# A change to a kernel

A Trainium2 kernel in Tile. Each change is traced through the code before it is run; then its result is given, and at the end why.

## The inputs

From the reference program:

~~~python
kernel_name = 'mk_xattn_seq_d2_seqx_r2_f949a3'
~~~

The reference program's inputs, by name, type and shape:

~~~text
x: float32 [8, 100, 640]
ctx_2048: float32 [8, 722, 1024]
fside_S_0: float32 [100]
L0_xattn_Wq: float32 [640, 640]
L0_xattn_Wk: float32 [640, 1024]
L0_xattn_Wv: float32 [640, 1024]
L0_xattn_Wk_ip: float32 [640, 1024]
L0_xattn_Wv_ip: float32 [640, 1024]
L0_xattn_Wo: float32 [640, 640]
L0_xattn_bo: float32 [640]
L1_xattn_Wq: float32 [640, 640]
L1_xattn_Wk: float32 [1024, 640]
L1_xattn_Wv: float32 [1024, 640]
L1_xattn_Wk_ip: float32 [1024, 640]
L1_xattn_Wv_ip: float32 [1024, 640]
L1_xattn_Wout: float32 [640, 640]
L1_xattn_bout: float32 [640]
~~~

## The kernel

This version passes the check below. Parts that the changes do not touch are left out, as marked.

~~~python
import math
from contextlib import ExitStack
import concourse.bass as bass
import concourse.tile as tile
from concourse import mybir
from concourse.masks import make_identity
from concourse._compat import with_exitstack
F32 = mybir.dt.float32
AF = mybir.ActivationFunctionType
ALU = mybir.AluOpType
AX = mybir.AxisListType
P = 128
B = 8
S = 100
C = 640
CC = 1024
NT = 77
NI = 645
NL = NI - 5 * P
NK = NI + NT
SA = 64
KA = 512
KB = NK - KA
H = 20
D = C // H
NC_ = C // P
NCC = CC // P
NTAIL = NL + NT
SCALE = 1.0 / math.sqrt(D)
SEM_SCALE = 0.5
NU = 2 * B
HC = C // 2
HK = NCC // 2
NB = 5
BLOCKS = [(j * P, (j + 1) * P if j < NB - 1 else NI) for j in range(NB)]
NX = NI - (NB - 1) * P
BIG = [(0, 256), (256, 512), (512, NI)]
PAIRS = [(2 * i, 2 * i + 1) for i in range(NU // 2 - 1)]
GROUPS = [list(p) for p in PAIRS] + [[NU - 2], [NU - 1]]
# ... lines 40 to 57 left out
):
    nc = tc.nc
    PSUM = bass.MemoryType.PSUM
    const = ctx.enter_context(tc.tile_pool(name="const", bufs=1))
    wpool = ctx.enter_context(tc.tile_pool(name="w", bufs=1))
    cpool = ctx.enter_context(tc.tile_pool(name="ctx", bufs=2))
    dram = ctx.enter_context(tc.tile_pool(name="scratch", bufs=1, space=bass.MemoryType.DRAM))
    kt_d = [[dram.tile([P, B * NT], F32, tag=f"kt{l}_{c}", name=f"kt_d{l}_{c}") for c in range(NC_)] for l in range(2)]
    vt_d = [dram.tile([B * NT, C], F32, tag=f"vt{l}", name=f"vt_d{l}") for l in range(2)]
    vl_d = [dram.tile([B * NL, C], F32, tag=f"vl{l}", name=f"vl_d{l}") for l in range(2)]
    x1_d = [dram.tile([P, 2, NC_, S], F32, tag=f"x1_{g}", name=f"x1_d{g}") for g in range(B // 2)]
    q_d = [
        [dram.tile([P, 2, NC_, S], F32, tag=f"q{l}_{g}", name=f"q_d{l}_{g}") for g in range(B // 2)] for l in range(2)
    ]
    k_d = [dram.tile([P, NC_, NI], F32, tag=f"k_{u}", name=f"k_d{u}") for u in range(NU)]
    v_d = [dram.tile([NB * P, C], F32, tag=f"v_{u}", name=f"v_d{u}") for u in range(NU)]
    g_d = [dram.tile([NT, NI], F32, tag=f"g_{b}", name=f"g_d{b}") for b in range(B)]
    ident = const.tile([P, P], F32, tag="ident", name="ident")
    make_identity(nc, ident)
    bias_sb = const.tile([P, 2, NC_], F32, tag="bias", name="bias_sb")
    mask_sb = const.tile([S, 2], F32, tag="mask", name="mask_sb")
    nc.vector.memset(mask_sb[:, 0:1], 1.0)
    W = {}
    def load_quarters(kind, src, n):
        rows = src.rearrange("(k p) n -> p k n", p=P)
        for i in range(2):
            for j in range(2):
                load_quarter(kind, rows, n, i, j)
    def load_quarter(kind, rows, n, i, j):
        t = wpool.tile([P, HK, n], F32, tag=f"w{kind}{i}{j}", name=f"w{kind}{i}{j}")
        nc.sync.dma_start(t, rows[:, HK * i : HK * (i + 1), n * j : n * (j + 1)])
        W[kind, f"b{i + 1}{j + 1}"] = t
    def weight_sums(kind, n, engines):
        b11, b12, b21, b22 = (W[kind, f"b{x}"] for x in ("11", "12", "21", "22"))
        t2, t3, t4 = (wpool.tile([P, HK, n], F32, tag=f"w{kind}t{x}", name=f"w{kind}t{x}") for x in (2, 3, 4))
        W[kind, "t1"], W[kind, "t2"], W[kind, "t3"], W[kind, "t4"] = b12, t2, t3, t4
        first, then = engines
        first.tensor_tensor(t3, b22, b12, ALU.subtract)
        first.tensor_tensor(t2, t3, b11, ALU.add)
        then.tensor_tensor(b12, b12, b11, ALU.subtract)
        then.tensor_tensor(t4, b21, t2, ALU.subtract)
    def load_wv(src):
        load_quarters("v", src, HC)
    def load_wk(src):
        load_quarters("k", src, 2 * P)
        W["k", 4] = wpool.tile([P, NCC, P], F32, tag="wk4", name="wk4")
        nc.sync.dma_start(W["k", 4], src.rearrange("(k p) n -> p k n", p=P)[:, :, 4 * P :])
    def load_x(us, n0, n1):
        t = cpool.tile([P, 2, NCC, NX], F32, tag="x", name=f"x_{us[0]}_{n0}")
        for i, u in enumerate(us):
            nc.sync.dma_start(t[:, i, :, : n1 - n0], ip_t[u % B].rearrange("k p n -> p k n")[:, :, n0:n1])
        return t
    def product_ps(name):
        return pj[0].tile([P, 512], F32, tag="pj", name=name)
# ... lines 112 to 114 left out
        ps = {}
        n = c11.free_size()
        def flat(which):
            a = ps[which][:, :n]
            return a if len(c11.shape) == 2 else a.rearrange("p (r n) -> p r n", r=c11.shape[1])
        def first():
            ps["a"] = product_ps(f"{name}_a")
            product(ps["a"], 1, False)
            nc.scalar.copy(c11, flat("a"))
        def sixth():
            ps["b"] = product_ps(f"{name}_b")
            product(ps["b"], 6, False)
            nc.vector.tensor_tensor(c12, flat("b"), c11, ALU.add)
        def second():
            product(ps["a"], 2, True)
            nc.scalar.copy(c11, flat("a"))
        def seventh():
            ps["c"] = product_ps(f"{name}_c")
            product(ps["c"], 7, False)
            nc.vector.tensor_tensor(c21, flat("c"), c12, ALU.add)
        def fifth():
            ps["d"] = product_ps(f"{name}_d")
            product(ps["d"], 5, False)
            nc.vector.tensor_tensor(c22, flat("d"), c21, ALU.add)
        def fourth():
            ps["e"] = product_ps(f"{name}_e")
            product(ps["e"], 4, False)
            nc.vector.tensor_tensor(c21, flat("e"), c21, ALU.add)
        def third():
            product(ps["d"], 3, True)
            nc.vector.tensor_tensor(c12, flat("d"), c12, ALU.add)
        return [first, sixth, second, seventh, fifth, fourth, third]
    WHICH = {1: "b11", 2: "b21", 3: "b22", 4: "t4", 5: "t1", 6: "t2", 7: "t3"}
    def token_sums(a11, a12, a21, a22, s1, s2, s3, s4):
        nc.vector.tensor_tensor(s1, a21, a22, ALU.add)
        nc.vector.tensor_tensor(s2, s1, a11, ALU.subtract)
        nc.gpsimd.tensor_tensor(s3, a11, a21, ALU.subtract)
        nc.gpsimd.tensor_tensor(s4, a12, s2, ALU.subtract)
        return {1: a11, 2: a12, 3: s4, 4: a22, 5: s1, 6: s2, 7: s3}
    TH = B * NT // 2
    TR = TH - 2 * P
    with ExitStack() as es:
        fp = es.enter_context(tc.tile_pool(name="first", bufs=1))
        pj.append(es.enter_context(tc.tile_pool(name="ps_first", bufs=8, space=PSUM)))
        xt = fp.tile([P, B, NC_, S], F32, tag="x", name="xt")
        wq0 = []
        nc.sync.dma_start(xt[:, :4], x_t[:, :4])
        for k in range(NC_):
            t = fp.tile([P, C], F32, tag="wq", name=f"wq0_{k}", bufs=NC_)
# ... lines 164 to 166 left out
        text = fp.tile([P, NCC, B * NT], F32, tag="text", name="text")
# ... lines 168 to 173 left out
        left_sb = fp.tile([P, NCC, B * NL], F32, tag="left", name="left_sb")
# ... lines 175 to 177 left out
        for c in range(NC_):
            t = fp.tile([P, B * S], F32, tag="q", name=f"q0_{c}", bufs=2)
# ... lines 180 to 194 left out
        st = fp.tile([P, 4, HK, TH], F32, tag="s", name="s_text")
# ... lines 196 to 199 left out
        def text_k(l):
            t = fp.tile([P, 2, 512], F32, tag="ev", name=f"kt4_{l}", bufs=2)
# ... lines 202 to 210 left out
            for r in range(2):
                t = fp.tile([P, 2, 2, C // 2], F32, tag="evs", name=f"kt_{l}_{r}", bufs=2)
                def product(ps, which, go_on, r=r):
                    for k in range(HK):
                        nc.tensor.matmul(
                            ps[:, :TH], lhsT=W["k", WHICH[which]][:, k, r * P : (r + 1) * P],
                            rhs=sums[which][:, k, :],
                            start=(k == 0 and not go_on), stop=(k == HK - 1), skip_group_check=True,
                        )
# ... lines 220 to 227 left out
        def text_v(l):
            t = fp.tile([P, 2, 512], F32, tag="ev", name=f"vtr_{l}", bufs=2)
# ... lines 230 to 245 left out
        def text_v_blocks(l):
            for r in range(2):
                t = fp.tile([P, 2, 2, HC], F32, tag="evs", name=f"vt_{l}_{r}", bufs=2)
                def product(ps, which, go_on, r=r):
                    for k in range(HK):
                        nc.tensor.matmul(
                            ps[:, :HC], lhsT=sums[which][:, k, r * P : (r + 1) * P], rhs=W["v", WHICH[which]][:, k, :],
                            start=(k == 0 and not go_on), stop=(k == HK - 1), skip_group_check=True,
                        )
                for f in seven(f"psvt_{l}_{r}", product, tuple(t[:, h, m] for h in range(2) for m in range(2))):
                    f()
                for h in range(2):
                    nc.gpsimd.dma_start(
                        vt_d[l][h * TH + r * P : h * TH + (r + 1) * P, :].rearrange("r (m n) -> r m n", m=2), t[:, h]
                    )
        wl = {}
        def load_left(l):
            for k in range(NCC):
                wl[l, k] = fp.tile([P, C], F32, tag="wl", name=f"wl_{l}_{k}", bufs=NCC)
                nc.sync.dma_start(wl[l, k], wvi[l][k * P : (k + 1) * P, :])
        def left_v(l):
            ps = product_ps(f"psvl_{l}")
            for k in range(NCC):
                for m in range(2):
                    nc.tensor.matmul(
                        ps[64 * m : 64 * m + B * NL, :HC], lhsT=left_sb[:, k, :],
                        rhs=wl[l, k][:, m * HC : (m + 1) * HC],
                        start=(k == 0), stop=(k == NCC - 1),
                    )
            t = fp.tile([P, HC], F32, tag="evl", name=f"vl_{l}", bufs=1)
            for m in range(2):
                rows = slice(64 * m, 64 * m + B * NL)
                nc.scalar.copy(t[rows], ps[rows, :HC])
                nc.gpsimd.dma_start(vl_d[l][:, m * HC : (m + 1) * HC], t[rows])
        def sums_of(kind):
            weight_sums(kind, {"v": HC, "k": 2 * P}[kind], (nc.vector, nc.gpsimd))
        with tc.manual_schedule(engines={mybir.EngineType.PE}):
            sums_of("k")
            text_k(0)
            load_wk(wkt[1])
            text_v(0)
            sums_of("v")
            load_left(0)
            text_v_blocks(0)
            load_wv(wvt[1])
            sums_of("k")
            text_k(1)
            load_wk(wki[0])
            left_v(0)
            text_v(1)
            sums_of("v")
            load_left(1)
            text_v_blocks(1)
            load_wv(wvi[0])
            sums_of("k")
            sums_of("v")
            left_v(1)
    ps_sc = ctx.enter_context(tc.tile_pool(name="ps_sc", bufs=1, space=PSUM))
    ps_pt = ctx.enter_context(tc.tile_pool(name="ps_pt", bufs=2, space=PSUM))
    pj[0] = ctx.enter_context(tc.tile_pool(name="ps_pj", bufs=2, space=PSUM))
    spool = ctx.enter_context(tc.tile_pool(name="sums", bufs=1))
    opool = ctx.enter_context(tc.tile_pool(name="made", bufs=2))
    kpool = ctx.enter_context(tc.tile_pool(name="k", bufs=2))
    vpool = ctx.enter_context(tc.tile_pool(name="v", bufs=2))
    tpool = ctx.enter_context(tc.tile_pool(name="tail", bufs=2))
    ppool = ctx.enter_context(tc.tile_pool(name="p", bufs=2))
    stat = ctx.enter_context(tc.tile_pool(name="stat", bufs=3))
    one = ctx.enter_context(tc.tile_pool(name="one", bufs=1))
    ks, vs, qs_, vts, sems, texts, kt5 = {}, {}, {}, {}, {}, {}, {}
    group_of = {u: (g, us.index(u)) for g, us in enumerate(GROUPS) for u in us}
    hsg, resg = {}, {}
    def load_q(u):
        l, b = divmod(u, B)
        t = tpool.tile([P, NC_, S], F32, tag="q", name=f"q_{u}")
        nc.sync.dma_start(t, q_d[l][b // 2][:, b % 2])
        qs_[u] = t
    def load_vt(u):
        l, b = divmod(u, B)
        t = tpool.tile([NTAIL, C], F32, tag="vt", name=f"vt_{u}")
        nc.sync.dma_start(t[:NL], vl_d[l][b * NL : (b + 1) * NL, :])
        nc.sync.dma_start(t[NL:], vt_d[l][b * NT : (b + 1) * NT, :])
        vts[u] = t
    def load_k(u, c):
        l, b = divmod(u, B)
        t = kpool.tile([P, NK], F32, tag="k", name=f"k_{u}_{c}")
        if u < LAST or c < 2:
            nc.sync.dma_start(t[:, :NI], k_d[u][:, c, :])
        nc.sync.dma_start(t[:, NI:], kt_d[l][c][:, b * NT : (b + 1) * NT])
        ks[u, c] = t
    def load_v(u, c):
        t = vpool.tile([P, NB, P], F32, tag="v", name=f"v_{u}_{c}")
        nc.sync.dma_start(t, v_d[u].rearrange("(j p) n -> p j n", p=P)[:, :, c * P : (c + 1) * P])
        vs[u, c] = t
    def load_sem(u):
        b = u % B
        t = one.tile([P, NC_, NT], F32, tag="kt5", name=f"kt5_{u}")
        for c in range(NC_):
            nc.sync.dma_start(t[:, c, :], kt_d[1][c][:, b * NT : (b + 1) * NT])
        kt5[u] = t
    def load_g(u):
        t = one.tile([NT, NI], F32, tag="g", name=f"g_{u}")
        nc.sync.dma_start(t, g_d[u % B])
        texts[u] = t
    def load_res(g):
        us = GROUPS[g]
        l, b = divmod(us[0], B)
        t = one.tile([P, 2, NC_, S], F32, tag="res", name=f"res_{g}")
        n = len(us)
        if l == 0:
            nc.sync.dma_start(t[:, :n], x_t[:, b : b + n])
        else:
            nc.sync.dma_start(t[:, :n], x1_d[b // 2][:, b % 2 : b % 2 + n])
        resg[g] = t
    def pair_tasks(us):
        l = us[0] // B
        tasks, xs = [], {}
        if l:
            text = {}
            def load_text():
                text[0] = one.tile([P, NCC, 2 * NT], F32, tag="textt", name=f"textt_{us[0]}")
                b = us[0] % B
                nc.sync.dma_start(text[0], text_t.rearrange("k p n -> p k n")[:, :, b * NT : (b + 2) * NT])
            tasks.append((0.0, load_text))
        for j, (n0, n1) in enumerate(BLOCKS):
            n = n1 - n0
            sums, vo, ko = {}, {}, {}
            def begin(j=j, n=n, sums=sums, vo=vo, ko=ko):
                if j == 0:
                    xs[0] = load_x(us, *BLOCKS[0])
                if j + 1 < NB:
                    xs[j + 1] = load_x(us, *BLOCKS[j + 1])
                x = xs[j][:, :, :, :n]
                t = spool.tile([P, 4, HK, NX], F32, tag="s", name=f"s_{us[0]}_{j}")
                a11, a12, a21, a22 = (x[:, i, HK * h : HK * (h + 1)] for i in range(2) for h in range(2))
                sums.update(token_sums(a11, a12, a21, a22, *(t[:, i, :, :n] for i in range(4))))
                vo[0] = opool.tile([P, 2, C], F32, tag="vo", name=f"vo_{us[0]}_{j}")
                ko[0] = opool.tile([P, 2, NC_, NX], F32, tag="ko", name=f"ko_{us[0]}_{j}")
            def last_k(j=j, n=n, ko=ko):
                ps = product_ps(f"psk4_{us[0]}_{j}")
                for k in range(NCC):
                    nc.tensor.matmul(
                        ps[:, : 2 * n], lhsT=W["k", 4][:, k, :], rhs=xs[j][:, :, k, :n],
                        start=(k == 0), stop=(k == NCC - 1),
                    )
                nc.scalar.copy(ko[0][:, :, 4, :n], ps[:, : 2 * n].rearrange("p (i n) -> p i n", i=2))
            def text_by_image(i, j=j, n0=n0, n=n):
                ps = product_ps(f"psg_{us[i]}_{j}")
                for k in range(NCC):
                    nc.tensor.matmul(
                        ps[:NT, :n], lhsT=text[0][:, k, i * NT : (i + 1) * NT], rhs=xs[j][:, i, k, :n],
                        start=(k == 0), stop=(k == NCC - 1),
                    )
                t = one.tile([NT, NX], F32, tag="gst", name=f"gst_{us[i]}_{j}", bufs=2)
                nc.scalar.copy(t[:, :n], ps[:NT, :n])
                nc.gpsimd.dma_start(g_d[us[i] % B][:, n0 : n0 + n], t[:, :n])
            def v_product(ps, which, go_on, sums=sums):
                for k in range(HK):
                    nc.tensor.matmul(
                        ps[:, :HC], lhsT=sums[which][:, k, :P], rhs=W["v", WHICH[which]][:, k, :],
                        start=(k == 0 and not go_on), stop=(k == HK - 1), skip_group_check=True,
                    )
            def k_product(ps, which, go_on, sums=sums, n=n):
                for r in range(2):
                    for k in range(HK):
                        nc.tensor.matmul(
                            ps[:, r * n : (r + 1) * n],
                            lhsT=W["k", WHICH[which]][:, k, r * P : (r + 1) * P], rhs=sums[which][:, k, :],
                            start=(r == 0 and k == 0 and not go_on), stop=(k == HK - 1), skip_group_check=True,
                        )
            def v_step(i, j=j, vo=vo, made={}, v_product=v_product):
                if i == 0:
                    o = vo[0]
                    made[j] = seven(
                        f"psv_{us[0]}_{j}", v_product, (o[:, 0, :HC], o[:, 0, HC:], o[:, 1, :HC], o[:, 1, HC:])
                    )
                made[j][i]()
                if i == 6:
                    for h, u in enumerate(us):
                        nc.gpsimd.dma_start(v_d[u][j * P : (j + 1) * P, :], vo[0][:, h])
            def k_step(i, j=j, n0=n0, n=n, ko=ko, made={}, k_product=k_product):
                if i == 0:
                    o = ko[0]
                    made[j] = seven(
                        f"psk_{us[0]}_{j}", k_product,
                        tuple(o[:, h, 2 * m : 2 * m + 2, :n] for h in range(2) for m in range(2)),
                    )
                made[j][i]()
                if i == 6:
                    for h, u in enumerate(us):
                        nc.gpsimd.dma_start(k_d[u][:, :, n0 : n0 + n], ko[0][:, h, :, :n])
            tasks.append((0.0, begin))
            tasks.append((3.6, last_k))
            if l:
                tasks += [(1.8, lambda i=i, f=text_by_image: f(i)) for i in range(2)]
            steps = [
                [(2.15, lambda i=i, f=v_step: f(i)) for i in range(7)],
                [(1.8, lambda i=i, f=k_step: f(i)) for i in range(7)],
            ]
            tasks += steps[1] + steps[0] if us[0] == 0 and j == 0 else steps[0] + steps[1]
        return tasks
    def big_block(u, m):
        n0, n1 = BIG[m]
        if m < 2:
            t = cpool.tile([P, NCC, 2 * NX], F32, tag="x", name=f"x_{u}_{n0}")
        else:
            t = spool.tile([P, NCC, 2 * NX], F32, tag="s", name=f"x_{u}_{n0}")
        nc.sync.dma_start(t[:, :, : n1 - n0], ip_t[u % B].rearrange("k p n -> p k n")[:, :, n0:n1])
        return t
    def plain_product(dst, n, lhs, rhs, name):
        ps = product_ps(name)
        m = dst.shape[0]
        for k in range(NCC):
            nc.tensor.matmul(ps[:m, :n], lhsT=lhs(k), rhs=rhs(k), start=(k == 0), stop=(k == NCC - 1))
        nc.scalar.copy(dst, ps[:m, :n])
    def wk_plain(c):
        def w(k):
            if c == 4:
                return W["k", 4][:, k]
            return W["k", f"b{k // HK + 1}{c // 2 + 1}"][:, k % HK, c % 2 * P : (c % 2 + 1) * P]
        return w
    def single_tasks(u):
        tasks, xs, text = [], {}, {}
        def begin():
            b = u % B
            for m in range(3):
                xs[m] = big_block(u, m)
            text[0] = one.tile([P, NCC, 2 * NT], F32, tag="textt", name=f"textt_{u}")
            nc.sync.dma_start(text[0][:, :, :NT], text_t.rearrange("k p n -> p k n")[:, :, b * NT : (b + 1) * NT])
        def k_one(c, m):
            n0, n1 = BIG[m]
            t = opool.tile([P, 256], F32, tag="ko", name=f"ko1_{u}_{c}_{m}")
            plain_product(t[:, : n1 - n0], n1 - n0, wk_plain(c), lambda k: xs[m][:, k, : n1 - n0], f"psk1_{u}_{c}_{m}")
            nc.gpsimd.dma_start(k_d[u][:, c, n0:n1], t[:, : n1 - n0])
        def v_one(j, h):
            t = opool.tile([P, HC], F32, tag="vo", name=f"vo1_{u}_{j}_{h}")
            at = j % 2 * P
            plain_product(
                t, HC, lambda k: xs[j // 2][:, k, at : at + P],
                lambda k: W["v", f"b{k // HK + 1}{h + 1}"][:, k % HK], f"psv1_{u}_{j}_{h}",
            )
            nc.gpsimd.dma_start(v_d[u][j * P : (j + 1) * P, h * HC : (h + 1) * HC], t)
        def text_one(m):
            n0, n1 = BIG[m]
            t = one.tile([NT, 2 * NX], F32, tag="gst", name=f"gst_{u}_{m}", bufs=2)
            plain_product(
                t[:, : n1 - n0], n1 - n0, lambda k: text[0][:, k, :NT], lambda k: xs[m][:, k, : n1 - n0],
                f"psg_{u}_{m}",
            )
            nc.gpsimd.dma_start(g_d[u % B][:, n0:n1], t[:, : n1 - n0])
        tasks.append((0.0, begin))
        for m in range(3):
            n = BIG[m][1] - BIG[m][0]
            tasks += [(0.0137 * n, lambda c=c, m=m: k_one(c, m)) for c in range(NC_)]
            tasks.append((0.0137 * n, lambda m=m: text_one(m)))
            tasks += [(4.3, lambda j=j, h=h: v_one(j, h)) for j in range(2 * m, min(2 * m + 2, NB)) for h in range(2)]
        return tasks
    LAST = NU - 1
    def last_tasks():
        u, b = LAST, LAST % B
        xs, wv, text = {}, {}, {}
        def begin():
            for m in range(3):
                xs[m] = big_block(u, m)
            text[0] = one.tile([P, NCC, 2 * NT], F32, tag="textt", name=f"textt_{u}")
            nc.sync.dma_start(text[0][:, :, :NT], text_t.rearrange("k p n -> p k n")[:, :, b * NT : (b + 1) * NT])
            for c, (tag, n) in enumerate((("wvt2", HC), ("wvt3", HC), ("wvt4", HC), ("wkt2", 2 * P), ("wkt3", 2 * P))):
                t = wpool.tile([P, HK, n], F32, tag=tag, name=f"wvl_{c}")
                t = t[:, :, : 2 * P].rearrange("p a (b n) -> p a b n", b=2)
                src = wvi[1].rearrange("(a b p) n -> p a b n", p=P, b=2)
                for a in range(HK):
                    nc.sync.dma_start(t[:, a], src[:, a, :, c * P : (c + 1) * P])
                wv[c] = t
        def text_one(m):
            n0, n1 = BIG[m]
            t = one.tile([NT, 2 * NX], F32, tag="gst", name=f"gst_{u}_{m}", bufs=2)
            plain_product(
                t[:, : n1 - n0], n1 - n0, lambda k: text[0][:, k, :NT], lambda k: xs[m][:, k, : n1 - n0],
                f"psg_{u}_{m}",
            )
            nc.gpsimd.dma_start(g_d[b][:, n0:n1], t[:, : n1 - n0])
        def k_one(c, m):
            n0, n1 = BIG[m]
            n = n1 - n0
            if c < 2:
                dst = opool.tile([P, 256], F32, tag="ko", name=f"ko1_{u}_{c}_{m}")[:, :n]
            else:
                if m == 0:
                    load_k(u, c)
                dst = ks[u, c][:, n0:n1]
            plain_product(dst, n, wk_plain(c), lambda k: xs[m][:, k, :n], f"psk1_{u}_{c}_{m}")
            if c < 2:
                nc.gpsimd.dma_start(k_d[u][:, c, n0:n1], dst)
        def v_one(c, j):
            if c < 2:
                dst = opool.tile([P, P], F32, tag="vo", name=f"vo1_{u}_{c}_{j}")
            else:
                if j == 0:
                    vs[u, c] = vpool.tile([P, NB, P], F32, tag="v", name=f"v_{u}_{c}")
                dst = vs[u, c][:, j, :]
            at = j % 2 * P
            plain_product(
                dst, P, lambda k: xs[j // 2][:, k, at : at + P], lambda k: wv[c][:, k // 2, k % 2], f"psv1_{u}_{c}_{j}"
            )
            if c < 2:
                nc.gpsimd.dma_start(v_d[u][j * P : (j + 1) * P, c * P : (c + 1) * P], dst)
        n = [b - a for a, b in BIG]
        return (
            [(0.0, begin)] + [(0.0137 * n[m], lambda m=m: text_one(m)) for m in range(3)],
            [[(0.0137 * n[m], lambda c=c, m=m: k_one(c, m)) for m in range(3)] for c in range(NC_)],
            [[(1.8, lambda c=c, j=j: v_one(c, j)) for j in range(NB)] for c in range(NC_)],
        )
    sem_state = {}
    def sem_logits(u):
        ps = ps_pt.tile([P, 512], F32, tag="pt", name=f"psm1_{u}")
        for c in range(NC_):
            nc.tensor.matmul(
                ps[:S, :NT], lhsT=qs_[u][:, c, :], rhs=kt5[u][:, c, :], start=(c == 0), stop=(c == NC_ - 1)
            )
        st = stat.tile([S, 3], F32, tag="sst", name=f"sst_{u}", bufs=2)
        tp = one.tile([S, NT], F32, tag="tp", name=f"tp_{u}")
        nc.vector.tensor_reduce(st[:, 0:1], ps[:S, :NT], AX.X, ALU.max, negate=True)
        nc.scalar.activation(tp, ps[:S, :NT], AF.Exp, bias=st[:, 0:1], accum_out=st[:, 1:2])
        nc.vector.reciprocal(st[:, 2:3], st[:, 1:2])
        nc.vector.tensor_scalar(tp, tp, st[:, 2:3], None, ALU.mult)
        sem_state[u] = tp
    def sem_transpose(u):
        ps = ps_pt.tile([P, 512], F32, tag="pt", name=f"psm2_{u}")
        nc.tensor.transpose(ps[:NT, :S], sem_state[u], ident[:S, :S])
        tpt = one.tile([NT, S], F32, tag="tpt", name=f"tpt_{u}")
        nc.scalar.copy(tpt, ps[:NT, :S])
        sem_state[u] = tpt
    def sem_scores(u, g):
        if g == 0:
            sems[u] = tpool.tile([S, NI], F32, tag="sem", name=f"sem_{u}")
        n0, n1 = ((0, 323), (323, NI))[g]
        ps = ps_pt.tile([P, 512], F32, tag="pt", name=f"psm4_{u}_{g}")
        nc.tensor.matmul(ps[:S, : n1 - n0], lhsT=sem_state[u], rhs=texts[u][:, n0:n1], start=True, stop=True)
        nc.scalar.activation(sems[u][:, n0:n1], ps[:S, : n1 - n0], AF.Copy, scale=SEM_SCALE * SCALE)
    wos, qst = {}, {}
    def load_wo(kind, src, g):
        for c in range(NC_):
            t = wpool.tile([P, NC_, P], F32, tag="wo", name=f"{kind}_{g}_{c}", bufs=2)
            nc.sync.dma_start(t, src.rearrange("(k p) n -> p k n", p=P)[:, :, c * P : (c + 1) * P])
            wos[kind, g, c] = t
    def out_piece(g, c):
        us = GROUPS[g]
        l, n = us[0] // B, len(us)
        res, cols = resg[g], len(us) * S
        ps = ps_pt.tile([P, 512], F32, tag="pt", name=f"pso_{g}_{c}")
        for k in range(NC_):
            nc.tensor.matmul(
                ps[:, :cols], lhsT=wos["o", g, c][:, k, :], rhs=hsg[g][:, :n, k, :],
                start=(k == 0), stop=(k == NC_ - 1),
            )
        r = res[:, :n, c, :]
        nc.vector.scalar_tensor_tensor(
            r, ps[:, :cols].rearrange("p (b s) -> p b s", s=S), bias_sb[:, l, c : c + 1], r, ALU.add, ALU.add
        )
        if l:
            b = us[0] % B
            nc.gpsimd.dma_start(out.rearrange("b p c s -> p b c s")[:, b : b + n, c, :], r)
        elif c == NC_ - 1:
            nc.gpsimd.dma_start(x1_d[g], res)
    def q_piece(g, c):
        if c == 0:
            qst[g] = one.tile([P, 2, NC_, S], F32, tag="qst", name=f"qst_{g}")
        ps = ps_pt.tile([P, 512], F32, tag="pt", name=f"psq1_{g}_{c}")
        for k in range(NC_):
            nc.tensor.matmul(
                ps[:, : 2 * S], lhsT=wos["q", g, c][:, k, :], rhs=resg[g][:, :, k, :],
                start=(k == 0), stop=(k == NC_ - 1),
            )
        nc.scalar.activation(
            qst[g][:, :, c, :], ps[:, : 2 * S].rearrange("p (b s) -> p b s", s=S), AF.Copy, scale=SCALE
        )
        if c == NC_ - 1:
            nc.gpsimd.dma_start(q_d[1][g], qst[g])
    last_w, last_ps = {}, []
    def last_out_weights():
        for i, (tag, n) in enumerate((("wv00", HC), ("wv10", HC), ("wv11", HC))):
            t = wpool.tile([P, HK, n], F32, tag=tag, name=f"wol_{i}").rearrange("p a n -> p (a n)")
            for h in range(2):
                c = 2 * i + h
                if c < NC_:
                    w = t[:, h * C : (h + 1) * C].rearrange("p (k n) -> p k n", k=NC_)
                    nc.sync.dma_start(w, wo[1].rearrange("(k p) n -> p k n", p=P)[:, :, c * P : (c + 1) * P])
                    last_w[c] = w
        r = resg[len(GROUPS) - 1][:, 0]
        nc.gpsimd.tensor_tensor(r, r, bias_sb[:, 1].unsqueeze(2).to_broadcast([P, NC_, S]), ALU.add)
    def last_out(ks_):
        for k in ks_:
            for c in range(NC_):
                nc.tensor.matmul(
                    last_ps[0][:, c * S : (c + 1) * S], lhsT=last_w[c][:, k, :], rhs=hsg[len(GROUPS) - 1][:, 0, k, :],
                    start=(k == 0 and c == 0), stop=(k == NC_ - 1), skip_group_check=True,
                )
    def last_out_begin():
        last_ps.append(product_ps("pso_last"))
        last_out(range(NC_ - 1))
    def last_out_end():
        last_out([NC_ - 1])
        r = resg[len(GROUPS) - 1][:, 0].rearrange("p c s -> p (c s)")
        nc.vector.tensor_tensor(r, last_ps[0][:, : NC_ * S], r, ALU.add)
        nc.sync.dma_start(out[B - 1], resg[len(GROUPS) - 1][:, 0])
    pr, stats, sct = {}, {}, {}
    def scores(u, c, part):
        k0, k1 = ((0, KA), (KA, NK))[part]
        if part == 0:
            pr[u, c] = ppool.tile([S, 4, NK], F32, tag="p", name=f"p_{u}_{c}")
            stats[u, c] = stat.tile([S, 14, 4], F32, tag="st", name=f"st_{u}_{c}")
        sc = ps_sc.tile([P, 4, 512], F32, tag="sc", name=f"sc_{u}_{c}_{part}")
        for i in range(4):
            rows = slice(32 * i, 32 * i + 32)
            nc.tensor.matmul(
                sc[:S, i, : k1 - k0], lhsT=qs_[u][rows, c, :], rhs=ks[u, c][rows, k0:k1], start=True, stop=True
            )
        p, st, l = pr[u, c], stats[u, c], u // B
        n = min(k1, NI) - k0
        if l == 0:
            nc.vector.tensor_reduce(st[:, part, :], sc[:S, :, :n], AX.X, ALU.max, negate=True)
        for i in range(4):
            if l == 0:
                img, sign = sc[:S, i, :n], 1.0
            else:
                img, sign = p[:, i, k0 : k0 + n], -1.0
                nc.vector.tensor_tensor_reduce(
                    out=img, in0=sc[:S, i, :n], in1=sems[u][:, k0 : k0 + n], scale=-1.0, scalar=3.0e38,
                    op0=ALU.add, op1=ALU.min, accum_out=st[:, part, i : i + 1],
                )
            nc.scalar.activation(
                p[:, i, k0 : k0 + n], img, AF.Exp, bias=st[:, part, i : i + 1], scale=sign,
                accum_out=st[:, 3 + part, i : i + 1],
            )
        if part == 0:
            return
        nc.vector.tensor_reduce(st[:, 2, :], sc[:S, :, n:KB], AX.X, ALU.max, negate=True)
        for i in range(4):
            nc.scalar.activation(
                p[:, i, NI:], sc[:S, i, n:KB], AF.Exp, bias=st[:, 2, i : i + 1], accum_out=st[:, 5, i : i + 1]
            )
        lo, f, rz, mul = st[:, 6, :], st[:, 7:9, :], st[:, 9:11, :], st[:, 11:13, :]
        nc.vector.tensor_tensor(lo, st[:, 0, :], st[:, 1, :], ALU.min)
        nc.vector.tensor_tensor(f, lo.unsqueeze(1).to_broadcast([S, 2, 4]), st[:, 0:2, :], ALU.subtract)
        nc.scalar.activation(f, f, AF.Exp)
        nc.vector.tensor_tensor(st[:, 3:5, :], st[:, 3:5, :], f, ALU.mult)
        nc.vector.tensor_tensor(st[:, 4, :], st[:, 3, :], st[:, 4, :], ALU.add)
        nc.vector.reciprocal(rz, st[:, 4:6, :])
        nc.vector.scalar_tensor_tensor(
            mul, f, mask_sb[:, l : l + 1], rz[:, 0:1, :].to_broadcast([S, 2, 4]), ALU.mult, ALU.mult
        )
        for i in range(4):
            nc.scalar.activation(p[:, i, :KA], p[:, i, :KA], AF.Copy, scale=mul[:, 0, i : i + 1])
        nc.vector.tensor_tensor(
            p[:, :, KA:NI], p[:, :, KA:NI], mul[:, 1, :].unsqueeze(2).to_broadcast([S, 4, NI - KA]), ALU.mult
        )
        nc.vector.tensor_tensor(
            p[:, :, NI:], p[:, :, NI:], rz[:, 1, :].unsqueeze(2).to_broadcast([S, 4, NT]), ALU.mult
        )
    pts = {}
    def transposes(u, c, j):
        if j == 0:
            pts[u, c] = one.tile([P, 6, 4, S], F32, tag="pt", name=f"pt_{u}_{c}")
        pt, p = pts[u, c], pr[u, c]
        parts = ((0, SA), (SA, S))
        ps = [ps_pt.tile([P, 2, 4, SA], F32, tag="pt", name=f"pspt_{u}_{c}_{j}_{h}") for h in range(2)]
        for jj in range(2):
            rows = P if j + jj < 5 else NTAIL
            for i in range(4):
                for h, (q0, q1) in enumerate(parts):
                    nc.tensor.transpose(
                        ps[h][:rows, jj, i, : q1 - q0], p[q0:q1, i, (j + jj) * P : (j + jj) * P + rows],
                        ident[q0:q1, q0:q1],
                    )
        for jj, n, rows in ((0, 2, P),) if j < 4 else ((0, 1, P), (1, 1, NTAIL)):
            for h, (q0, q1) in enumerate(parts):
                dst, src = pt[:rows, j + jj : j + jj + n, :, q0:q1], ps[h][:rows, jj : jj + n, :, : q1 - q0]
                if h:
                    nc.scalar.copy(dst, src)
                else:
                    nc.vector.tensor_copy(dst, src)
    def values(u, c):
        g, at = group_of[u]
        if c == 0 and at == 0:
            hsg[g] = one.tile([P, 2, NC_, S], F32, tag="hs", name=f"hs_{g}")
        pt = pts[u, c]
        ps = ps_pt.tile([P, 512], F32, tag="pt", name=f"pv_{u}_{c}")
        for j in range(6):
            for i in range(4):
                if j < 5:
                    lhs = vs[u, c][:, j, i * D : (i + 1) * D]
                else:
                    lhs = vts[u][:, (4 * c + i) * D : (4 * c + i + 1) * D]
                rows = P if j < 5 else NTAIL
                nc.tensor.matmul(
                    ps[32 * i : 32 * i + 32, :S], lhsT=lhs, rhs=pt[:rows, j, i, :],
                    start=(j == 0), stop=(j == 5),
                )
        nc.vector.tensor_copy(hsg[g][:, at, c, :], ps[:, :S])
    AHEAD = 1.2
    def second_weights(kind):
        (load_wv if kind == "v" else load_wk)({"v": wvi, "k": wki}[kind][1])
        weight_sums(kind, {"v": HC, "k": 2 * P}[kind], (nc.gpsimd, nc.gpsimd))
    def production():
        plan = []
        for i in range(1, len(PAIRS)):
            tasks = pair_tasks(PAIRS[i])
            if i == B // 2 - 1:
                at = max(n for n, (t, _) in enumerate(tasks) if t == 2.15) + 1
                tasks = tasks[:at] + [(0.0, lambda: second_weights("v"))] + tasks[at:]
                tasks.append((0.0, lambda: second_weights("k")))
            plan.append((10 * (i - 1) - AHEAD, 10 * i - AHEAD, tasks))
        def plain_weights():
            for kind, src, n in (("v", wvi[1], HC), ("k", wki[1], 2 * P)):
                load_quarter(kind, src.rearrange("(k p) n -> p k n", p=P), n, 0, 1)
        n = 5 * (NU - 4)
        plan.append((n - AHEAD, n + 10 - AHEAD, [(0.0, plain_weights)] + single_tasks(NU - 2)))
        g, k, v = last_tasks()
        n = 5 * LAST
        plan.append((n - 5 - AHEAD, n - AHEAD, g + k[0] + v[0]))
        plan.append((n - AHEAD, n + 0.5, k[1] + v[1]))
        plan += [
            (n + 0.5, n + 1.5, k[2]),
            (n + 1.5, n + 2.5, k[3]),
            (n + 2.5, n + 3.3, v[2]),
            (n + 3.3, n + 4.0, k[4]),
            (n + 4.0, n + 4.5, v[3]),
            (n + 4.5, n + 5.0, v[4]),
        ]
        timed = []
        for a, b, tasks in plan:
            total, done = sum(t for t, _ in tasks), 0.0
            for t, f in tasks:
                timed.append((a + (b - a) * done / total, f))
                done += t
        return timed
    def small_work(u, p):
        at = [[] for _ in range(4)]
        if NU > u + 1 >= B:
            w = u + 1
            if p == 3:
                at[2].append(lambda: sem_logits(w))
            if p == 4:
                at[0].append(lambda: sem_transpose(w))
                at[2].append(lambda: sem_scores(w, 0))
                at[3].append(lambda: sem_scores(w, 1))
        g = next((g for g, us in enumerate(GROUPS) if us[-1] == u - 1), None)
        if g is not None and p == 1:
            for i, c in enumerate(range(NC_)):
                at[min(i, 3)].append(lambda c=c: out_piece(g, c))
        if g is not None and g < B // 2 and p == 2:
            for i, c in enumerate(range(NC_)):
                at[min(i, 3)].append(lambda c=c: q_piece(g, c))
        return at
    def loads(u, p):
        g = next((g for g, us in enumerate(GROUPS) if us[-1] == u - 1), None)
        if p == 0:
            for i, us in enumerate(GROUPS):
                if us[-1] == u:
                    load_res(i)
            if g is not None:
                load_wo("o", wo[GROUPS[g][0] // B], g)
        if p == 1 and g is not None and g < B // 2:
            load_wo("q", wq[1], g)
        if p == 2 and u + 1 < NU:
            load_vt(u + 1)
            load_q(u + 1)
            if u + 1 >= B:
                load_sem(u + 1)
    def run(fs):
        for f in fs:
            f()
    with tc.manual_schedule(engines={mybir.EngineType.PE}):
        for _, f in pair_tasks(PAIRS[0]):
            f()
        load_q(0)
        load_vt(0)
        load_k(0, 0)
        todo = production()
        done = [0]
        def make(until):
            while done[0] < len(todo) and todo[done[0]][0] < until:
                todo[done[0]][1]()
                done[0] += 1
        make(0.0)
        last = None
        for u in range(NU):
            for p in range(NC_):
                n = NC_ * u + p
                at = small_work(u, p)
                loads(u, p)
                scores(u, p, 0)
                make(n + 0.12)
                run(at[0])
                make(n + 0.25)
                if last:
                    transposes(*last, 0)
                make(n + 0.37)
                run(at[1])
                make(n + 0.5)
                if p == 4 and NU > u + 1 >= B:
                    load_g(u + 1)
                if last:
                    transposes(*last, 2)
                scores(u, p, 1)
                make(n + 0.62)
                run(at[2])
                make(n + 0.75)
                if u < LAST or p < 2:
                    load_v(u, p)
                nu, np_ = (u, p + 1) if p < 4 else (u + 1, 0)
                if nu < LAST or nu == LAST and np_ < 2:
                    load_k(nu, np_)
                if last:
                    transposes(*last, 4)
                make(n + 0.87)
                run(at[3])
                make(n + 1)
                if last:
                    values(*last)
                last = (u, p)
                if n == NC_ * NU - 2:
                    last_out_weights()
        last_out_begin()
        for j in range(0, 6, 2):
            transposes(*last, j)
        values(*last)
        last_out_end()
def kernel(
    x, ctx_2048, fside_S_0,
    L0_xattn_Wq, L0_xattn_Wk, L0_xattn_Wv, L0_xattn_Wk_ip, L0_xattn_Wv_ip, L0_xattn_Wo, L0_xattn_bo,
    L1_xattn_Wq, L1_xattn_Wk, L1_xattn_Wv, L1_xattn_Wk_ip, L1_xattn_Wv_ip, L1_xattn_Wout, L1_xattn_bout,
):
# ... lines 878 to 883 left out
    def given(name, a):
        a = np.ascontiguousarray(a)
        arrays[name] = a
        return nc.dram_tensor(name, a.shape, mybir.dt.from_np(a.dtype), kind="ExternalInput").ap()
# ... lines 888 to 904 left out
    ):
        w.append([given(f"{name}0", np.asarray(first).T), given(f"{name}1", np.asarray(second))])
    out = nc.dram_tensor("out_0", (B, P, NC_, S), F32, kind="ExternalOutput").ap()
    with tile.TileContext(nc) as tc:
        two_layer_xattn(tc, x_t, ip_t, text_t, left_t, text_n, mask, bias, *w, out)
    r = run_bass_kernel_spmd(nc, [arrays], core_ids=[0])
    got = r.results[0]["out_0"]
    return np.ascontiguousarray(got.transpose(0, 3, 2, 1).reshape(B, S, C))
~~~

## The check

Each version is built for the chip and then run in the instruction-level simulator with its race detector on. The run must end, and the outputs must be finite and agree with the reference within bounds. A version can fail by a data race, a semaphore race, a deadlock, NaN or inf, wrong values, a read of memory that it has not written, or a refusal by the build. The simulator fills memory that was never written with NaN and refuses most reads of bytes that still belong to an earlier tile. Tile gives a tile its slot at its first write; tiles of one tag take their slots in the order in which the code first writes them, while other ready work may be reordered; a deadlock over slots is found when the kernel is built.

## Change 1, to the kernel above

~~~diff
--- before.py
+++ after.py
@@ -18,7 +18,6 @@
 NI = 645
 NL = NI - 5 * P
 NK = NI + NT
-SA = 64
 KA = 512
 KB = NK - KA
 H = 20
@@ -298,7 +297,6 @@
             text_v_blocks(1)
             load_wv(wvi[0])
             sums_of("k")
-            sums_of("v")
             left_v(1)
     ps_sc = ctx.enter_context(tc.tile_pool(name="ps_sc", bufs=1, space=PSUM))
     ps_pt = ctx.enter_context(tc.tile_pool(name="ps_pt", bufs=2, space=PSUM))
@@ -441,7 +439,11 @@
                 [(2.15, lambda i=i, f=v_step: f(i)) for i in range(7)],
                 [(1.8, lambda i=i, f=k_step: f(i)) for i in range(7)],
             ]
-            tasks += steps[1] + steps[0] if us[0] == 0 and j == 0 else steps[0] + steps[1]
+            if us[0] == 0 and j == 0:
+                v_sums = (0.0, lambda: weight_sums("v", HC, (nc.vector, nc.gpsimd)))
+                tasks += steps[1][:4] + [v_sums] + steps[1][4:] + steps[0]
+            else:
+                tasks += steps[0] + steps[1]
         return tasks
     def big_block(u, m):
         n0, n1 = BIG[m]
@@ -526,17 +528,17 @@
         def k_one(c, m):
             n0, n1 = BIG[m]
             n = n1 - n0
-            if c < 2:
+            if c < 3:
                 dst = opool.tile([P, 256], F32, tag="ko", name=f"ko1_{u}_{c}_{m}")[:, :n]
             else:
                 if m == 0:
                     load_k(u, c)
                 dst = ks[u, c][:, n0:n1]
             plain_product(dst, n, wk_plain(c), lambda k: xs[m][:, k, :n], f"psk1_{u}_{c}_{m}")
-            if c < 2:
+            if c < 3:
                 nc.gpsimd.dma_start(k_d[u][:, c, n0:n1], dst)
         def v_one(c, j):
-            if c < 2:
+            if c < 3:
                 dst = opool.tile([P, P], F32, tag="vo", name=f"vo1_{u}_{c}_{j}")
             else:
                 if j == 0:
@@ -546,7 +548,7 @@
             plain_product(
                 dst, P, lambda k: xs[j // 2][:, k, at : at + P], lambda k: wv[c][:, k // 2, k % 2], f"psv1_{u}_{c}_{j}"
             )
-            if c < 2:
+            if c < 3:
                 nc.gpsimd.dma_start(v_d[u][j * P : (j + 1) * P, c * P : (c + 1) * P], dst)
         n = [b - a for a, b in BIG]
         return (
@@ -704,25 +706,18 @@
     pts = {}
     def transposes(u, c, j):
         if j == 0:
-            pts[u, c] = one.tile([P, 6, 4, S], F32, tag="pt", name=f"pt_{u}_{c}")
-        pt, p = pts[u, c], pr[u, c]
-        parts = ((0, SA), (SA, S))
-        ps = [ps_pt.tile([P, 2, 4, SA], F32, tag="pt", name=f"pspt_{u}_{c}_{j}_{h}") for h in range(2)]
-        for jj in range(2):
-            rows = P if j + jj < 5 else NTAIL
-            for i in range(4):
-                for h, (q0, q1) in enumerate(parts):
-                    nc.tensor.transpose(
-                        ps[h][:rows, jj, i, : q1 - q0], p[q0:q1, i, (j + jj) * P : (j + jj) * P + rows],
-                        ident[q0:q1, q0:q1],
-                    )
-        for jj, n, rows in ((0, 2, P),) if j < 4 else ((0, 1, P), (1, 1, NTAIL)):
-            for h, (q0, q1) in enumerate(parts):
-                dst, src = pt[:rows, j + jj : j + jj + n, :, q0:q1], ps[h][:rows, jj : jj + n, :, : q1 - q0]
-                if h:
-                    nc.scalar.copy(dst, src)
-                else:
-                    nc.vector.tensor_copy(dst, src)
+            pts[u, c] = one.tile([P, 6, 4 * S], F32, tag="pt", name=f"pt_{u}_{c}")
+        rows = P if j < 5 else NTAIL
+        ps = ps_pt.tile([P, 512], F32, tag="pt", name=f"pspt_{u}_{c}_{j}")
+        for i in range(4):
+            nc.tensor.transpose(
+                ps[:rows, i * S : (i + 1) * S], pr[u, c][:, i, j * P : j * P + rows], ident[:S, :S]
+            )
+        dst, src = pts[u, c][:rows, j, :], ps[:rows, : 4 * S]
+        if j % 3 == 2:
+            nc.scalar.copy(dst, src)
+        else:
+            nc.vector.tensor_copy(dst, src)
     def values(u, c):
         g, at = group_of[u]
         if c == 0 and at == 0:
@@ -737,7 +732,7 @@
                     lhs = vts[u][:, (4 * c + i) * D : (4 * c + i + 1) * D]
                 rows = P if j < 5 else NTAIL
                 nc.tensor.matmul(
-                    ps[32 * i : 32 * i + 32, :S], lhsT=lhs, rhs=pt[:rows, j, i, :],
+                    ps[32 * i : 32 * i + 32, :S], lhsT=lhs, rhs=pt[:rows, j, i * S : (i + 1) * S],
                     start=(j == 0), stop=(j == 5),
                 )
         nc.vector.tensor_copy(hsg[g][:, at, c, :], ps[:, :S])
@@ -761,40 +756,53 @@
         plan.append((n - AHEAD, n + 10 - AHEAD, [(0.0, plain_weights)] + single_tasks(NU - 2)))
         g, k, v = last_tasks()
         n = 5 * LAST
-        plan.append((n - 5 - AHEAD, n - AHEAD, g + k[0] + v[0]))
-        plan.append((n - AHEAD, n + 0.5, k[1] + v[1]))
-        plan += [
-            (n + 0.5, n + 1.5, k[2]),
-            (n + 1.5, n + 2.5, k[3]),
-            (n + 2.5, n + 3.3, v[2]),
-            (n + 3.3, n + 4.0, k[4]),
-            (n + 4.0, n + 4.5, v[3]),
-            (n + 4.5, n + 5.0, v[4]),
-        ]
-        timed = []
-        for a, b, tasks in plan:
-            total, done = sum(t for t, _ in tasks), 0.0
-            for t, f in tasks:
-                timed.append((a + (b - a) * done / total, f))
-                done += t
-        return timed
+        plan.append((n - 5 - AHEAD, n - 1, g + k[0] + v[0] + k[1] + v[1]))
+        plan.append((n - 1, n + 1, k[2] + v[2]))
+        plan += [(n + 1.5, n + 2.5, k[3]), (n + 2.5, n + 3.5, k[4]), (n + 3.5, n + 4.5, v[3]), (n + 4.5, n + 5, v[4])]
+        return [(at, f) for a, b, tasks in plan for at, f in spread(a, b, tasks)]
+    def spread(a, b, tasks):
+        parts = [(max(a, n), min(b, n + 1)) for n in range(math.floor(a), math.ceil(b))]
+        own = [(hi - lo) * (5.3 + small_time(math.floor(lo))) for lo, hi in parts]
+        total = sum(t for t, _ in tasks)
+        level = (total + sum(own)) / (b - a)
+        while True:
+            room = [max(0.0, level * (hi - lo) - o) for (lo, hi), o in zip(parts, own)]
+            if sum(room) <= total * 1.001:
+                break
+            level *= 0.999
+        placed, done, i, before = [], 0.0, 0, 0.0
+        scale = sum(room) / total
+        for t, f in tasks:
+            at = done * scale
+            while i < len(parts) - 1 and at >= before + room[i]:
+                before += room[i]
+                i += 1
+            lo, hi = parts[i]
+            placed.append((lo + (hi - lo) * min(1.0, (at - before) / max(room[i], 1e-9)), f))
+            done += t
+        return placed
+    def small_time(n):
+        if not 0 <= n < NC_ * NU:
+            return 0.0
+        u, p = divmod(n, NC_)
+        return sum(t for fs in small_work(u, p) for t, _ in fs)
     def small_work(u, p):
         at = [[] for _ in range(4)]
         if NU > u + 1 >= B:
             w = u + 1
             if p == 3:
-                at[2].append(lambda: sem_logits(w))
+                at[2].append((0.9, lambda: sem_logits(w)))
             if p == 4:
-                at[0].append(lambda: sem_transpose(w))
-                at[2].append(lambda: sem_scores(w, 0))
-                at[3].append(lambda: sem_scores(w, 1))
+                at[0].append((0.2, lambda: sem_transpose(w)))
+                at[2].append((0.6, lambda: sem_scores(w, 0)))
+                at[3].append((0.6, lambda: sem_scores(w, 1)))
         g = next((g for g, us in enumerate(GROUPS) if us[-1] == u - 1), None)
         if g is not None and p == 1:
             for i, c in enumerate(range(NC_)):
-                at[min(i, 3)].append(lambda c=c: out_piece(g, c))
+                at[(0, 0, 1, 2, 3)[i]].append((0.85 * len(GROUPS[g]), lambda c=c: out_piece(g, c)))
         if g is not None and g < B // 2 and p == 2:
             for i, c in enumerate(range(NC_)):
-                at[min(i, 3)].append(lambda c=c: q_piece(g, c))
+                at[(0, 0, 1, 2, 3)[i]].append((1.7, lambda c=c: q_piece(g, c)))
         return at
     def loads(u, p):
         g = next((g for g, us in enumerate(GROUPS) if us[-1] == u - 1), None)
@@ -811,9 +819,6 @@
             load_q(u + 1)
             if u + 1 >= B:
                 load_sem(u + 1)
-    def run(fs):
-        for f in fs:
-            f()
     with tc.manual_schedule(engines={mybir.EngineType.PE}):
         for _, f in pair_tasks(PAIRS[0]):
             f()
@@ -826,6 +831,11 @@
             while done[0] < len(todo) and todo[done[0]][0] < until:
                 todo[done[0]][1]()
                 done[0] += 1
+        def between(n, a, b, small):
+            for i, (_, f) in enumerate(small):
+                make(n + a + (b - a) * (i + 1) / (len(small) + 1))
+                f()
+            make(n + b)
         make(0.0)
         last = None
         for u in range(NU):
@@ -834,32 +844,27 @@
                 at = small_work(u, p)
                 loads(u, p)
                 scores(u, p, 0)
-                make(n + 0.12)
-                run(at[0])
-                make(n + 0.25)
+                between(n, 0.0, 0.4, at[0])
                 if last:
                     transposes(*last, 0)
-                make(n + 0.37)
-                run(at[1])
-                make(n + 0.5)
+                    transposes(*last, 1)
+                between(n, 0.4, 0.6, at[1])
                 if p == 4 and NU > u + 1 >= B:
                     load_g(u + 1)
                 if last:
                     transposes(*last, 2)
+                    transposes(*last, 3)
                 scores(u, p, 1)
-                make(n + 0.62)
-                run(at[2])
-                make(n + 0.75)
-                if u < LAST or p < 2:
+                between(n, 0.6, 0.85, at[2])
+                if u < LAST or p < 3:
                     load_v(u, p)
                 nu, np_ = (u, p + 1) if p < 4 else (u + 1, 0)
-                if nu < LAST or nu == LAST and np_ < 2:
+                if nu < LAST or nu == LAST and np_ < 3:
                     load_k(nu, np_)
                 if last:
                     transposes(*last, 4)
-                make(n + 0.87)
-                run(at[3])
-                make(n + 1)
+                    transposes(*last, 5)
+                between(n, 0.85, 1.0, at[3])
                 if last:
                     values(*last)
                 last = (u, p)
~~~

### Trace

1. The hunks, in order.
- Constant `SA` goes.
- `sums_of("v")` leaves the first phase. In `pair_tasks` a zero-time `v_sums` enters for pair 0, block 0, after four k steps (tags `wvt2..4`, in-place `b12`).
- `last_tasks`: `k_one` and `v_one` thresholds go from `c < 2` to `c < 3` (tags `ko`, `vo`, `k`, `v`, DRAM `k_d`, `v_d`).
- `transposes` becomes one bank per `j`, with `pt` shaped `[P, 6, 4*S]`; the `values` rhs index follows.
- `production` gains `spread` and `small_time`; `small_work` returns pairs; `run` goes and `between` comes.
- Main loop: `transposes` is called six times, and `load_v` and `load_k` get `p < 3` and `np_ < 3`.

2. Is `SA` still used? Its only printed uses were in `transposes` and its `parts`, both replaced. `run` was called only for `at[0..3]`, and those calls are replaced too.

3. Do the v weight sums exist before a v product uses them? `load_wv(wvi[0])` stays in the first phase and sets `W["v","b.."]`. In pair 0, block 0 the list is k steps 0 to 3, then `v_sums`, k steps 4 to 6, then the v steps. `W["v", WHICH[which]]` is looked up when the step is called, so t1 to t4 are already the new tiles. The in-place `b12` subtract follows the reads by `t3`; Tile tracks that write after read. The old `wvt2..4` readers are the products of `text_v_blocks(1)`, earlier in PE order, so the slots come free. `left_v(1)` reads `wl`, not these. Closed.

4. Are the new transposes legal? For j=0 the source is `pr[:, i, 0:128]` on 100 partitions, the identity is `[:100,:100]`, and the output is `ps[:128, i*100:(i+1)*100]`. For j=2 it is columns 256 to 384. For j=5, rows = `NTAIL` = 5+77 = 82 and the columns are 640 to 722 = NK. Four outputs span 400 fp32, inside one 512-fp32 bank. The Trainium skill's PSUM page says a `first_mm` clears only bits, not data, so packed transposes with nothing accumulating keep their data. The copies take `ps[:rows, :400]` into `pt[:rows, j, :]`, on ScalarE for j=2 and 5 and VectorE otherwise; both may read PSUM. `values` reads `pt[:rows, j, i*S:(i+1)*S]` with 82 rows at j=5, exactly the written part. The final loop over `range(0, 6, 2)` needs a look.

5. That tail reads `for j in range(0, 6, 2): transposes(*last, j)`, and the diff shows no hunk there. Under the old function each call covered `j` and `j+1`. The new function covers only `j`. So for the final `last = (15, 4)` the calls are j=0, 2 and 4. The following `values(*last)` reads `pt[:rows, j, ...]` for j = 0 to 5. Slices j=1, 3 and 5 of `pt_15_4` are written by nobody. Its slot in `one` (one buffer) previously belonged to `pt_15_3`. This is a read of bytes not written in that tile, on every schedule.

6. Does the diff's last hunk reach that tail? Its last lines are `values(*last)` and `last = (u, p)`; after them come `last_out_weights()` and `last_out_begin()`, unaltered. So step 5 stands.

7. Next the moved threshold. In the main loop `nu == LAST and np_ < 3` now calls `load_k(15, 2)` at u=15, p=1. The body of `load_k` has no hunk: `if u < LAST or c < 2: nc.sync.dma_start(t[:, :NI], k_d[u][:, c, :])`. With u=15, c=2 this is false, so only `t[:, NI:]` (columns 645 to 722) is loaded.

8. Does anything else write `ks[15, 2][:, :645]`? `k_one(2, m)` now takes the `c < 3` arm: its `dst` is an `opool` tile, stored to `k_d[15][:, 2, n0:n1]`. No line fills the image part. Then `scores(15, 2, 0)` reads `ks[u, c][rows, 0:512]`, all unwritten, and part 1 reads 512 to 722, of which 512 to 645 is unwritten. The `k` slot it takes earlier held another k tile. This is a second certain read of foreign or unwritten bytes, and it comes at n=77, before the tail of step 5.

9. Could a deadlock over slots come before it, at the build? The `k` tag has two slots. At u=15, p=1, the window for `k[3]` is 76.5 to 77.5. `own` is 0.5·(5.3+4.25)=4.8 in the first half and 2.65 in the second, against total 8.8, so room is about 3.3 and 5.5 and the first task sits at 76.5. `make(n + 0.6)` runs it, and `load_k(15,3)` takes the slot of `k_15_0`, whose last reader `scores(15,0,1)` is behind it. Then `load_k(15,2)` takes that of `k_15_1`, after `scores(15,1,1)`, already earlier in PE order.

10. `k[4]` starts at 77.5, so `k_one(4,0)` runs before `scores(15,2,1)`. Its tile waits for the slot of `k_15_2`. Its matmuls write one `pj` bank and need no k slot; only the copy and the tail DMA wait. The next task lies near 77.9, after `scores(15,2,1)` in PE order, so PE reaches the release. No cycle.

11. The `v` tag: `v_15_2` is loaded at p=2 into the slot of `v_15_0`. `v_15_3` starts at 78.5, after `values(15,1)` at the end of p=2. `v_15_4` starts at 79.5, after `values(15,2)` at the end of p=3. DRAM `v_d` for c=2 is stored by 76 and read at 77.85. No cycle there either.

12. `spread` and `between`: pair windows end at 10i-1.2, so k and v stores precede the loads of their units. `small_time` calls `small_work` only after it is defined, and it only builds lambdas. The single-product windows have positive totals, so `scale` is finite. `begin` at time zero in a list stays first.

13. Weighing. The slot order and the transposes themselves hold on the printed lines. Two reads do not: `scores(15, 2, 0)` over image columns that `load_k` skips, and `values(15, 4)` over slices 1, 3 and 5. Both are certain on any schedule, and the first in program order is the k tile. The slot held earlier tiles, so a refused read is the forecast first failure.

Verdict before the run: it reads memory that it has not written, or goes out of bounds (chance of passing: 2 in 100).

### Result

The version read memory that it had not written, or went out of bounds.

~~~text
RuntimeError: Attempt to read data for sbuf tensor k_15_2_16038 (id: 902) accessed memory that's potentially conflicting with
  - k_15_1_15880 (line 328, id: 896)
~~~

## Trying a fix

Steps 7 and 8 found this fault: the message's `k_15_2` is the tile of `load_k(15, 2)`, and `k_15_1` is the earlier owner of its slot. `load_k` needs the moved threshold. Step 5's odd slices are the same slip in the closing loop, mended too.

~~~diff
--- before.py
+++ after.py
@@ -327,5 +327,5 @@
         l, b = divmod(u, B)
         t = kpool.tile([P, NK], F32, tag="k", name=f"k_{u}_{c}")
-        if u < LAST or c < 2:
+        if u < LAST or c < 3:
             nc.sync.dma_start(t[:, :NI], k_d[u][:, c, :])
         nc.sync.dma_start(t[:, NI:], kt_d[l][c][:, b * NT : (b + 1) * NT])
@@ -872,5 +872,5 @@
                     last_out_weights()
         last_out_begin()
-        for j in range(0, 6, 2):
+        for j in range(6):
             transposes(*last, j)
         values(*last)
~~~

`load_k(15, 2)` now fills columns 0 to 644 from `k_d[15]`, whose c=2 stores are issued before 76, ahead of the load at 76.85. Six closing transposes fill every slice that `values(15, 4)` reads. No tile is added; the three extra calls take `ps_pt` banks in turn, each released by its copy. A fault hidden behind the first read remains the main risk, a small one. Chance of passing: 90 in 100.

The patched version passed the check.

The patched version passes the check; it was not run on a chip. The patch cures both faults, keeps the whole change and adds no order beyond the data's own. The closing-loop hunk was not run alone, so no run proves it needed. In the forecast, "No tile is added" is false: each `transposes` call makes a `ps_pt` tile, so the closing loop makes three more.

## Why change 1 failed

A tile that is filled by store and reload needs its load to move with its store. Of the six `< 2` tests that became `< 3`, three are on the k path, where a fourth had to follow. Before the change, `k_one` for `c` = 2 wrote `ks[u, c][:, n0:n1]` itself, and each `transposes` call covered two `j`. On a chip, by the code, the four heads of `c` = 2 in unit 15 would be scored against the image keys that `k_15_1` left in the slot.

The trace in hindsight. Steps 7 and 8 decided it, and they hold. Step 9's slot order for `load_k(15,2)` is borne out by the message; its room of about 3.3 and 5.5 recounts to 3.4 and 5.5.

The second fault, in step 5, is real in the code. The first run stopped before reaching it, and the patched version, with `range(6)`, does not have it.

The failing version built and reached a run, and the patched version ran to the end, so the absence of a deadlock in steps 10 and 11 is borne out.

To carry over. When a threshold that splits work between a direct write and a store with reload is moved, find every test of that same threshold, including those in load helpers that the diff does not touch. When a helper's step per call shrinks, check the stride of every caller.
